# A change to a kernel

A Trainium2 kernel in raw Bass. Each change is traced through the code before it is run; then its result is given, and at the end why.

## The inputs

From the reference program:

~~~python
kernel_name = 'mk_vit_tower_d4_tok_img1024_r4_1d1927'
~~~

The reference program's inputs, by name, type and shape:

~~~text
x: float32 [16, 3, 96, 96]
L0_tok_cls_token: float32 [1, 1, 256]
L0_tok_cls_pos_embedding: float32 [1, 1, 256]
L0_tok_ln1_g: float32 [768]
L0_tok_ln1_b: float32 [768]
L0_tok_W: float32 [768, 256]
L0_tok_bias: float32 [256]
L0_tok_ln2_g: float32 [256]
L0_tok_ln2_b: float32 [256]
L0_attn_Wq: float32 [256, 256]
L0_attn_bq: float32 [256]
L0_attn_Wk: float32 [256, 256]
L0_attn_bk: float32 [256]
L0_attn_Wv: float32 [256, 256]
L0_attn_bv: float32 [256]
L0_attn_Wo: float32 [256, 256]
L0_attn_bo: float32 [256]
L0_attn_Weq: float32 [256, 256]
L0_attn_beq: float32 [256]
L0_attn_Wek: float32 [256, 256]
L0_attn_bek: float32 [256]
L0_attn_amp_w: float32 [16, 256]
L0_attn_amp_b: float32 [16]
L0_attn_ph_w: float32 [16, 256]
L0_attn_ph_b: float32 [16]
L0_attn_mix_w: float32 [16, 16, 16]
L0_attn_mix_b: float32 [16, 16]
L0_attn_ln_g: float32 [256]
L0_attn_ln_b: float32 [256]
L0_ffn_router_weight: float32 [16, 256]
L0_ffn_router_bias: float32 [16]
L0_ffn_gate_up_proj: float32 [16, 256, 512]
L0_ffn_gate_up_bias: float32 [16, 512]
L0_ffn_down_proj: float32 [16, 256, 256]
L0_ffn_down_bias: float32 [16, 256]
L1_attn_wq: float32 [2, 256, 128]
L1_attn_wk: float32 [2, 256, 128]
L1_attn_wv: float32 [2, 256, 128]
L1_attn_wo: float32 [2, 128, 256]
L1_ffn_Wr: float32 [256, 8]
L1_ffn_W1: float32 [8, 256, 352]
L1_ffn_W2: float32 [8, 256, 352]
L1_ffn_W3: float32 [8, 352, 256]
L2_attn_Wq: float32 [256, 256]
L2_attn_bq: float32 [256]
L2_attn_Wk: float32 [256, 256]
L2_attn_bk: float32 [256]
L2_attn_Wv: float32 [256, 256]
L2_attn_bv: float32 [256]
L2_attn_Wo: float32 [256, 256]
L2_attn_bo: float32 [256]
L2_ffn_w_ln1: float32 [256]
L2_ffn_w_ln2: float32 [256]
L2_ffn_W_kvd: float32 [256, 64]
L2_ffn_W_qd: float32 [256, 64]
L2_ffn_W_ku: float32 [64, 128]
L2_ffn_W_qu: float32 [64, 128]
L2_ffn_W_vu: float32 [64, 256]
L2_ffn_W_ropeq: float32 [64, 128]
L2_ffn_W_ropek: float32 [256, 128]
L2_ffn_W_o: float32 [256, 256]
L2_ffn_Wg_s: float32 [256, 256]
L2_ffn_Wu_s: float32 [256, 256]
L2_ffn_Wd_s: float32 [256, 256]
L2_ffn_Wg_r: float32 [7, 256, 256]
L2_ffn_Wu_r: float32 [7, 256, 256]
L2_ffn_Wd_r: float32 [7, 256, 256]
L2_ffn_W_router: float32 [256, 7]
L2_ffn_routing_bias: float32 [7]
L3_attn_in_proj_weight: float32 [768, 256]
L3_attn_in_proj_bias: float32 [768]
L3_attn_out_proj_weight: float32 [256, 256]
L3_attn_out_proj_bias: float32 [256]
L3_ffn_router_w: float32 [8, 256]
L3_ffn_w1: float32 [8, 256, 1024]
L3_ffn_w2: float32 [8, 1024, 256]
~~~

## The kernel

This version passes the check below. Parts that the changes do not touch are left out, as marked.

~~~python
from contextlib import ExitStack
import numpy as np
import concourse.bass as bass
from concourse import mybir
F32 = mybir.dt.float32
F32R = mybir.dt.float32r
U32 = mybir.dt.uint32
ALU = mybir.AluOpType
ACT = mybir.ActivationFunctionType
AX = mybir.AxisListType
P = 128
IMAGES, SEQ, D = 16, 37, 256
GRID, PATCH, CHANNELS = 6, 16, 3
PATCH_DIM = CHANNELS * PATCH * PATCH
TOKENS = IMAGES * SEQ
TILES = -(-TOKENS // P)
PADDED = TILES * P
LAST = TOKENS - (TILES - 1) * P
HALF = TOKENS // 2
Q_COLS = PADDED + 64
KT = D // P
PK = PATCH_DIM // P
HEADS, HD = 16, 16
# ... lines 24 to 26 left out
BLOCKS = -(-HEADS // REP)
BUNCHES, BUNCH = 4, IMAGES // 4
SLOT_HEADS = (0, 6, 12, 1, 7, 13, 2, 8, 14, 3, 9, 15, 4, 10, 5, 11)
PAIR = 64 + SEQ
# ... lines 31 to 43 left out
WEIGHTS = {
# ... lines 45 to 105 left out
    half = 64
# ... lines 107 to 121 left out
    rows = np.zeros((PADDED, D), f)
# ... lines 123 to 150 left out
def ordered(eng, sem, start=0):
    count = [0]
    def signal(ins):
        ins.then_inc(sem, 1)
        count[0] += 1
    def wait():
        eng.wait_ge(sem, start + count[0])
    def link(ins):
        signal(ins)
        wait()
    return link, signal, wait, count
def spread(ap, pattern, shape, **sizes):
    return ap.rearrange(pattern, **sizes).broadcast_to(shape)
def pipeline(eng, total, late, step, first=None):
# ... lines 165 to 174 left out
def build(nc, a, out):
    with ExitStack() as ctx:
        names = set()
        retired = []
        def sb(name, shape, dt=F32, where=ctx):
            return where.enter_context(nc.sbuf_tensor(name, shape, dt))
        def sem(name, where=None):
            assert name not in names
            names.add(name)
            if where is None:
                return ctx.enter_context(nc.semaphore(name))
            retired.append(nc.alloc_semaphore(name))
            return retired[-1]
# ... lines 188 to 191 left out
        ps = ctx.enter_context(nc.psum_tensor("ps", [P, 8, 512], F32))
# ... lines 193 to 198 left out
        x_fm = sb("x_fm", [P, KT, PADDED])
        v_dram = nc.dram_tensor("v_scratch", [PADDED, D], F32).ap()
        vh_dram = nc.dram_tensor("vh_scratch", [PADDED, HEADS * (HD + 1)], F32).ap()
        x_dram = nc.dram_tensor("x_scratch", [PADDED, D], F32).ap()
        def weight(name, k=KT):
            at, width = WEIGHT_AT[name]
            return w_sb[:, at:at + width].rearrange("p (k n) -> p k n", k=k)
# ... lines 206 to 211 left out
        def const(name):
            at, width = CONST_AT[name]
            return const_sb[:, at:at + width]
        ident = const("ident")
        loaded = {n: sem(f"loaded_{n}") for n in [*WEIGHTS, "cols", "tok_rows", "rows", "ident", "consts"]}
        norm = {n: sem(f"norm_{n}") for n in ("chain", "var", "rstd", "normed", "turned", "copied")}
# ... lines 218 to 220 left out
        def stay_awake(pe, count, bank=1):
            for _ in range(count):
                pe.matmul(ps[:, bank, 0:P], ident, ident, start=True, stop=True)
        GROUPS = ((0, 2), (2, 4), (4, TILES))
        def group_stats(dve, link, signal, wait, bufs, src, tiles, s_var, rms=False, parts=1):
# ... lines 226 to 269 left out
        def norm_parts(src, dst, rms=False, scale=None, follow=None, awake=(5, 0, 0, 0), given=False):
# ... lines 271 to 357 left out
        def fetch(sp, name, width, e, u):
            sp.dma_start(expert_w[0][:, u, 0:width], a[name][bass.ds(e, 1), :, :].rearrange("e p n -> p (e n)"))\
                .then_inc(s_w[u], 16)
# ... lines 361 to 390 left out
                    def _(sp):
                        sp.dma_start(w_sb[:, w_at:w_at + half_w], a["weights"][:, w_from:w_from + half_w])\
                            .then_inc(loaded["tok"], 16)
                        for t in range(TILES):
                            patches(sp, t, t % 2 == 0)
                        sp.wait_ge(s_pat[3], 16)
                        sp.wait_ge(s_fm[3], 16)
                        load(sp, "l0")
                        sp.dma_start(row_sb[:, FIRST_ROW:], a["rows"][:, FIRST_ROW:]
                                     .broadcast_to([P, ROW_COLS - FIRST_ROW])).then_inc(loaded["rows"], 16)
                        sp.wait_ge(loaded["l0"], 16)
                        load(sp, "l1")
# ... lines 403 to 467 left out
                        def products(t):
                            pe.wait_ge(s_fm[t], 16)
                            for k in range(PK):
                                pe.matmul(z[t], pat_fm[:, t, k, :], tok_ws[:, k, :], start=(k == 0), stop=False)
# ... lines 472 to 569 left out
        WIDE = 32
# ... lines 571 to 611 left out
        def attend(tag, new, st, placed, ctx_fm, made, out, q_fm, k_fm, eq_fm=None, ek_fm=None, mask=None, mask_op=None, scale=1.0):
# ... lines 613 to 615 left out
            FULL = HEADS * SEQ
            NR = tuple(len(range(g, HEADS, CLASS)) for g in range(BLOCKS))
            FROM = tuple(sum(NR[:g]) * SEQ for g in range(BLOCKS))
            PARTS = ((0, 4), (4, BLOCKS))
            QUAD = HEADS // 4
# ... lines 621 to 898 left out
        def project_attend(tag, layer, new, placed, ctx_fm, out, fms, biases, v_bias, fetch=None, mixing=None, v_fm=None, v_tm=None,
                           mask=None, mask_op=None):
# ... lines 901 to 915 left out
                    sem(f"{tag}_{n}", st) for n in ("unit", "done_a", "done_v", "vout", "pads", "ones", "vd"))
# ... lines 917 to 926 left out
                def target(i):
                    name, m, half = units[i]
                    dst = v_fm if name == "v" else fms[name]
                    return dst[:, m, half * HALF:(half + 1) * HALF], ps[:, banks[i], 0:HALF], col(biases[name], m)
# ... lines 931 to 963 left out
                    def _(dve):
                        dve.wait_ge(loaded["rows"], 16)
                        for t in range(TILES):
                            src = ps[:, 4 + t // 2, (t % 2) * D:(t % 2 + 1) * D]
                            dve.tensor_tensor(v_tm[:, t, :, 0:HD], src.rearrange("p (h d) -> p h d", d=HD),
                                              v_bias.rearrange("p (h d) -> p h d", d=HD), ALU.add).then_inc(s_vout, 1)
                        for i in range(halfway + 1):
                            if on_dve[i]:
                                dst, src, bias = target(i)
                                dve.wait_ge(s_unit, i + 1)
                                dve.tensor_scalar(dst, src, bias, None, ALU.add).then_inc(s_done_v, 1)
                            mixed("dve", dve, i)
                        att["dve_first_keys"](dve)
                        att["dve_steps"](dve)
                        out["dve_norm"](dve)
# ... lines 979 to 1019 left out
                    def _(sp):
                        sp.wait_ge(s_ones, 1)
                        for t in range(TILES):
                            if own_v:
                                sp.wait_ge(s_vout, t + 1)
                            else:
                                mixing["row_tile"](sp, t)
                            sp.dma_start(vh_dram[t * P:(t + 1) * P, :], v_tm[:, t, :, :].rearrange("p h d -> p (h d)"))\
                                .then_inc(s_vd, 16)
                        sp.wait_ge(s_vd, 16 * TILES)
                        placed[4](sp)
                        fetch_behind(att, sp, fetch)
# ... lines 1032 to 1038 left out
                    def _(sp):
                        placed[4](sp)
                    @block.gpsimd
                    def _(pool):
                        att["pool_keys"](pool, 0)
                        att["pool_blank_q"](pool)
                        for n in range(1, BUNCHES):
                            att["pool_keys"](pool, n)
                        att["pool_blank_p"](pool)
                        att["pool_end"](pool)
                        out["pool_ahead"](pool)
                        out["pool_norm"](pool)
                    @block.scalar
                    def _(act):
                        att["act_keys"](act, 1, 0)
                        act.preload_act_table(ACT.Exp)
                        att["act_last_rows"](act)
                        att["act_steps"](act, 0)
                        out["act_norm"](act)
                    @block.tensor
                    def _(pe):
                        stay_awake(pe, 8, 7)
                        att["pe_scores"](pe, 0)
                        att["pe_steps"](pe, 1, lambda pe: None, (0, 6, 4, 0, 0))
                        out["pe_norm"](pe)
                    @block.vector
                    def _(dve):
                        att["dve_first_keys"](dve)
                        att["dve_steps"](dve)
                        out["dve_norm"](dve)
        def project(tag, layer, jobs, v_terms, v_bias=None, v_tm=None, pads=(), between=None, prepare=None, then=None, layers=(), made=True, by_heads=False):
            rot = jobs[0][1] is not None
            swap = jobs[0][1] == "swap"
            both = rot and not swap
            slots = 2 if both else 4
            RING = 4
# ... lines 1075 to 1078 left out
            with ExitStack() as st:
                own_v = v_tm is None
                v_tm = v_tm if v_tm is not None else sb(f"{tag}_v_tm", [P, TILES, HEADS, HD + 1] if by_heads else [P, TILES, D],
                                                       where=st)
                t1 = sb(f"{tag}_rot_a", [P, RING, HALF], where=st)
                t2 = sb(f"{tag}_rot_b", [P, RING, HALF], where=st)
                swapped = sb(f"{tag}_swapped", [P, 2, HALF], where=st) if swap else None
                s_swap = sem(f"{tag}_swap", st)
                s_unit, s_v, s_vout, s_vd, s_pads, s_t, s_sum = (
                    sem(f"{tag}_{n}", st) for n in ("unit", "v", "vout", "vd", "pads", "t", "sum"))
                s_free = [sem(f"{tag}_free{i}", st) for i in range(slots)]
                with nc.Block() as block:
# ... lines 1091 to 1118 left out
                    def _(dve):
# ... lines 1120 to 1132 left out
                        def turned(i, b):
                            (_, _, _, _, cos, sin), _ = units[i]
                            slot = i % slots
                            src = ps[:, slot * 2 + b, 0:HALF] if both else ps[:, slot, 0:HALF]
                            if swap and b:
                                dve.wait_ge(s_swap, 2 * (i + 1))
                                src = swapped[:, i % 2, :]
                            dve.tensor_tensor(
                                (t1, t2)[b][:, i % RING, :].rearrange("p (i j) -> p i j", j=SEQ),
                                src.rearrange("p (i j) -> p i j", j=SEQ),
                                spread((cos, sin)[b], "p (a j) -> p a j", [P, HALF // SEQ, SEQ], a=1), ALU.mult)\
                                .then_inc(s_free[slot] if b else s_t, 1)
                        for i, ((_, _, dst, bias, _, _), half) in enumerate(units):
# ... lines 1146 to 1162 left out
                            elif slot % 2:
                                dve.wait_ge(s_unit, i + 1)
                                dst, src = dst[:, c0:c0 + HALF], ps[:, slot, 0:HALF]
# ... lines 1166 to 1207 left out
                    def _(sp):
                        if own_v:
                            for t in range(TILES):
                                sp.wait_ge(s_vout, t + 1)
                                if by_heads:
                                    sp.wait_ge(s_pads, 1)
                                    sp.dma_start(vh_dram[t * P:(t + 1) * P, :], v_tm[:, t, :, :].rearrange("p h d -> p (h d)"))\
                                        .then_inc(s_vd, 16)
                                else:
                                    sp.dma_start(v_dram[t * P:(t + 1) * P, :], v_tm[:, t, :]).then_inc(s_vd, 16)
                            sp.wait_ge(s_vd, 16 * TILES)
# ... lines 1219 to 1223 left out
        def plain(w_name, dst, bias=None):
            w = weight(w_name)
            return [([(w[:, k, m * P:(m + 1) * P], x_fm[:, k, :]) for k in range(KT)], None, dst[:, m, :],
                     None if bias is None else col(bias, m), None, None) for m in range(KT)]
        def value_terms(w_name):
            return [(weight(w_name)[:, k, :], x_fm[:, k, :]) for k in range(KT)]
        def out_parts(tag, st, ctx_fm, w_name, bias, target, norm_args, places, unread=0, affine=None, to=None):
# ... lines 1231 to 1246 left out
            def pool_ahead(pool):
                if bias is not None:
                    for t in range(TILES):
                        pool.tensor_tensor(target[:, t, :], target[:, t, :], bias, ALU.add).then_inc(s_bias, 1)
# ... lines 1251 to 1253 left out
            def pool_norm(pool):
# ... lines 1255 to 1258 left out
                if to is not None:
                    _, mv, ve, r = stat_bufs["affine"]
                    for g, (t0, t1) in enumerate(GROUPS):
                        pool.wait_ge(s_var, g + 1)
                        half = const("half")[:, 0:t1 - t0]
                        pool.tensor_tensor(r[:, t0:t1], ve[:, t0:t1], half, ALU.pow).then_inc(s_rstd, 1)
                        pool.tensor_tensor(root[:, t0:t1], mv[:, t0:t1, 1], half, ALU.pow).then_inc(s_rstd, 1)
                else:
                    gpsimd(pool)
            def dve_norm(dve):
                link, signal, wait, count = ordered(dve, s_add)
# ... lines 1270 to 1273 left out
                def ready(dve, g):
# ... lines 1275 to 1278 left out
                    else:
# ... lines 1280 to 1283 left out
                        wait()
# ... lines 1285 to 1291 left out
                    wait()
                def direct(dve, link_norm, g):
                    wait()
# ... lines 1295 to 1301 left out
                def first(g):
                    dve.wait_ge(s_mm, GROUPS[g][1])
                    affine_first(dve, link, signal, wait, target, s_var, None if affine is None else affine[0], value, g)
# ... lines 1305 to 1315 left out
        def mix_values(st, v_fm, v_tm):
# ... lines 1317 to 1325 left out
            s_ap, s_mm, s_chain, s_act, s_sup, s_pool = (
                sem(f"mix_{n}", st) for n in ("ap", "mm", "chain", "act", "sup", "pool"))
# ... lines 1328 to 1343 left out
            def scalar(act, i):
                if i == 4:
                    act.wait_ge(s_chain, 1)
# ... lines 1347 to 1349 left out
                    act.activation(sn[:, :, :], ph[:, :, :], ACT.Sin, scale=PI).then_inc(s_act, 1)
                    act.activation(hs[:, :, :], ph[:, :, :], ACT.Sin, scale=PI / 2).then_inc(s_act, 1)
            def vector(dve, i):
# ... lines 1353 to 1359 left out
                if i == FIRST:
                    link = steps["chain"][0]
# ... lines 1362 to 1365 left out
                    for j, trig in enumerate((hs, sn)):
# ... lines 1367 to 1370 left out
                if 0 <= t < TILES:
                    link = steps["chain"][0]
# ... lines 1373 to 1382 left out
            def gpsimd(pool, i):
                t = i - FIRST - 1
                if 0 <= t < TILES:
                    pool.wait_ge(s_sup, t + 1)
                    for j in range(2):
                        if j:
                            pool.wait_ge(s_pool, 2 * t + 1)
                        v = v_tm[:, t, :, 0:HD].rearrange("p (k h) d -> p k h d", k=KT)
                        pool.tensor_tensor(v, v, sup[:, t % 2, :, j, :, :], ALU.add).then_inc(s_pool, 1)
            def row_tile(sp, t):
                sp.wait_ge(s_pool, 2 * (t + 1))
# ... lines 1394 to 1467 stand in the diff
                            signal(dve.tensor_tensor(shifted[:, q, :, :], sc,
# ... lines 1469 to 1509 stand in the diff
            v_bd = sb("l3a_v_bd", [P, 4 * groups, KT, HPT, HD + 1], where=where)
            s_clear, s_clear_v = sem("l3a_clear", where), sem("l3a_clear_v", where)
            ON_DVE, PIECE = 24, 2
            s_placed = [sem(f"l3a_placed{i}", where) for i in range(len(parts))]
            def clear(pool):
                pool.memset(v_bd[:, 0:8, :, :, 0:HD], 0.0).then_inc(s_clear, 1)
                pool.memset(v_bd[:, 8:ON_DVE, :, :, 0:HD], 0.0).then_inc(s_clear, 1)
                pool.tensor_copy(v_bd[:, :, :, :, HD].rearrange("p b k h -> p b (k h)"),
                                 spread(const("vmask16"), "p (a h) -> p a h", [P, 4 * groups, HEADS], a=1))\
# ... lines 1519 to 1522 left out
            def place(sp, which):
                src = v_dram[0:TOKENS, :].rearrange("(s b) (k h d) -> s b k h d", b=SEQ, k=KT, h=HPT)
# ... lines 1525 to 1534 left out
        def attend_across(placed, ctx_fm, out, q_fm, k_fm, scale, fetch):
            S, HALF, QUAD = IMAGES, 2, 4
            tag = "l3a"
            REAL = (5, 8, 8, 8, 8)
            START = tuple(sum(REAL[:n]) for n in range(len(REAL)))
# ... lines 1540 to 1543 left out
            with ExitStack() as st:
                q_st = sb(f"{tag}_q_st", [P, HALF, KT, 4, 32], where=st)
                k_bd = sb(f"{tag}_k_bd", [P, 2, 8, KT, QUAD, S], where=st)
                shifted = sb(f"{tag}_shifted", [P, HEADS, S], where=st)
                top = sb(f"{tag}_top", [P, HEADS], where=st)
                probs = sb(f"{tag}_probs", [P, HEADS * S], where=st)
                p_fm = sb(f"{tag}_p_fm", [P, HALF, KT * 4, 32], where=st)
                recip = sb(f"{tag}_recip", [P, HEADS], where=st)
                ctx_tm = sb(f"{tag}_ctx_tm", [P, HEADS, HD], where=st)
                s_stage, s_kbd_a, s_kbd_v, s_scores, s_shift, s_probs, s_pt, s_pfm, s_av, s_ctx, \
                    s_ct, s_ctfm, s_soft, s_norm, s_zero, s_blank = (sem(f"{tag}_{n}", st) for n in (
# ... lines 1555 to 1565 left out
                with nc.Block() as block:
                    @block.sync
                    def _(sp):
                        place(sp, (1, 2))
                        sp.wait_ge(s_av, STEPS)
                        fetch(sp)
                    @block.gpsimd
                    def _(pool):
                        pool.memset(q_st[:, :, :, :, :], 0.0).then_inc(s_zero, 1)
                        pool.memset(p_fm[:, :, :, :], 0.0).then_inc(s_blank, 1)
                        out["pool_ahead"](pool)
                        out["pool_norm"](pool)
                    @block.scalar
                    def _(act):
                        def stage(n):
                            for a in range(HALF):
                                act.activation(q_st[:, a, :, :, a * S:(a + 1) * S], positions(q_fm, n)[:, :, a:8:2, :],
                                               ACT.Copy).then_inc(s_stage, 1)
                        def keys(n):
                            i0, i1 = REAL[n] - ON_ACT[n], REAL[n]
                            src = positions(k_fm, n)[:, :, i0:i1, :].rearrange("p k b s -> p b k s")
                            for o in range(QUAD):
                                act.activation(k_bd[:, n % 2, i0:i1, :, o, :], src, ACT.Copy,
                                               scale=const("headmask4")[:, o:o + 1]).then_inc(s_kbd_a, 1)
                        def contexts(n):
                            act.wait_ge(s_ct, n + 1)
                            src = ps[:, 7, 0:KT * P].rearrange("p (k b s) -> p k b s", k=KT, b=8)
                            act.activation(positions(ctx_fm, n)[:, :, 0:REAL[n], :], src[:, :, 0:REAL[n], :], ACT.Copy)\
                                .then_inc(s_ctfm, 1)
# ... lines 1595 to 1598 left out
                        for n in range(STEPS):
                            act.wait_ge(s_shift, n + 1)
                            if n >= 1:
                                act.wait_ge(s_pt, n)
                            act.activation(probs[:, :], shifted[:, :, :].rearrange("p h j -> p (h j)"),
                                           ACT.Exp, scale=scale).then_inc(s_probs, 1)
                            if n + 1 < STEPS:
                                act.wait_ge(s_scores, n + 1)
                                stage(n + 1)
                            act.wait_ge(s_pt, n + 1)
                            if n == 0:
                                act.wait_ge(s_blank, 1)
                            else:
                                act.wait_ge(s_av, n)
                            for a in range(HALF):
                                src = ps[:, 4, 0:KT * P].rearrange("p (c r) -> p c r", r=32)
                                act.activation(p_fm[:, a, :, a * S:(a + 1) * S], src[:, :, a * S:(a + 1) * S], ACT.Copy)\
                                    .then_inc(s_pfm, 1)
# ... lines 1617 to 1624 left out
                    def _(pe):
                        def contexts(n):
                            pe.wait_ge(s_ctx, n + 1)
                            if n >= 1:
                                pe.wait_ge(s_ctfm, n)
                            for k in range(KT):
                                mm = pe.transpose(ps[:, 7, k * P:(k + 1) * P],
                                                  ctx_tm[:, k * HPT:(k + 1) * HPT, :].rearrange("p h d -> p (h d)"), ident)
                            mm.then_inc(s_ct, 1)
                        def values(n):
                            pe.wait_ge(s_pfm, HALF * (n + 1))
# ... lines 1636 to 1638 left out
                            else:
                                pe.wait_ge(s_ctx, n)
# ... lines 1641 to 1650 left out
                            mm.then_inc(s_av, 1)
                        stay_awake(pe, 6, 5)
                        for n in range(STEPS):
                            pe.wait_ge(s_stage, HALF * (n + 1))
# ... lines 1655 to 1668 left out
                            mm.then_inc(s_scores, 1)
# ... lines 1670 to 1674 left out
                            pe.wait_ge(s_probs, n + 1)
                            for k in range(KT):
                                mm = pe.transpose(ps[:, 4, k * P:(k + 1) * P], probs[:, k * P:(k + 1) * P], ident)
                            mm.then_inc(s_pt, 1)
# ... lines 1679 to 1684 left out
                        pe.wait_ge(s_ctfm, STEPS)
# ... lines 1686 to 1689 left out
                    def _(dve):
                        scores = ps[:, 0:4, 0:QUAD * S].rearrange("p b (h j) -> p b h j", h=QUAD)
# ... lines 1692 to 1728 left out
                    def _(act):
                        act.activation(lat[:, 0:512], ps[:, 4, 0:512], ACT.Copy).then_inc(s_cp, 1)
                    @block.vector
                    def _(dve):
                        dve.tensor_copy(lat[:, 512:TOKENS], ps[:, 5, 0:TOKENS - 512]).then_inc(s_cp, 1)
                    @block.gpsimd
                    def _(pool):
                        pool.memset(lat[:, TOKENS:], 0.0).then_inc(s_cp, 1)
# ... lines 1737 to 1749 left out
        def column_experts(tag, held, w_in, E, top, H, R, gu_by, dn_by, after, ahead=(), bias=None, dense=None, source=None,
# ... lines 1751 to 1754 left out
            YS = 3
# ... lines 1756 to 1762 left out
            CE = E + E % 2
# ... lines 1764 to 1768 left out
            with ExitStack() as st:
                lg = sb(f"{tag}_lg", [P, TILES, E], where=st)
                red = sb(f"{tag}_red", [P, TILES], where=st)
                probs = sb(f"{tag}_probs", [P, TILES, E], where=st)
# ... lines 1773 to 1839 left out
                    sem(f"{tag}_r{n}", st) for n in ("chain", "raw", "exp", "tables", "zero", "pad", "chosen", "cnt",
                                                     "expert", "in", "marks", "hits", "sums", "rows", "to", "xd"))
# ... lines 1842 to 2399 left out
        def chunked_experts():
            E, top = L3_E, L3_TOP
            RING, ROWS = 4, 4
# ... lines 2403 to 2411 left out
            with ExitStack() as st:
# ... lines 2413 to 2417 left out
                scores = sb("l3_scores", [P, top, TILES, E], where=st)
# ... lines 2419 to 2439 left out
                s_mm, s_chain, s_tables, s_zero, s_chosen, s_cnt, s_in, s_marks, s_hits, s_sums, s_rows, s_to, s_xd, s_e, s_idx = (
                    sem(f"l3r_{n}", st) for n in ("mm", "chain", "tables", "zero", "chosen", "cnt", "in", "marks", "hits",
                                                  "sums", "rows", "to", "xd", "e", "idx"))
# ... lines 2443 to 2448 left out
                s_diag, s_sum, s_add, s_out = (sem(f"l3b_{n}", st) for n in ("diag", "sum", "add", "out"))
# ... lines 2450 to 2464 left out
                with nc.Block() as block:
                    @block.sync
                    def _(sp):
                        def fetch_expert(n):
                            w, s_here, _ = w_slot(n)
                            sp.dma_start(w[:, 0:width], a["l3_experts"][n, :, :]).then_inc(s_here, 16)
                        sp.dma_start(x_dram.rearrange("(t p) d -> p t d", p=P), xn[:, :, :]).then_inc(s_xd, 16)
                        for n in range(2, E):
                            if n >= RING:
                                sp.wait_ge(s_down, 2 * (n - RING + 1))
                            fetch_expert(n)
                        finish(sp, range(0, TILES, 2))
                        sp.wait_ge(s_out, 16 * TILES)
# ... lines 2478 to 2559 left out
                    def _(act):
                        for i, table in enumerate(("before", "ones")):
                            act.activation(tables[:, i, :], const(table), ACT.Copy).then_inc(s_tables, 1)
                        act.wait_ge(s_idx, 1)
                        act.activation(share[:, 1, :], share[:, 1, :], ACT.Exp).then_inc(s_e, 1)
                        act.preload_act_table(ACT.Gelu)
                        for e in range(E):
                            for j in range(MT // 2):
                                act.wait_ge(s_up, e * 4 + j + 1)
                                if e >= 2 and j == 0:
                                    act.wait_ge(s_down, 2 * (e - 1))
                                act.activation(hid[:, e % 2, 2 * j:2 * j + 2, :].rearrange("p i c -> p (i c)"),
                                               ps[:, 1 + j, 0:2 * CHUNK], ACT.Gelu).then_inc(s_hid, 1)
                        finish(act, range(1, TILES, 2))
                    @block.vector
                    def _(dve):
                        link, signal, wait, count = ordered(dve, s_chain)
# ... lines 2577 to 2586 left out
                        wait()
# ... lines 2588 to 2591 left out
                        total = ps[:, 6, TILES * E:(TILES + 1) * E]
# ... lines 2593 to 2665 left out
                        for t in range(TILES):
                            dve.wait_ge(s_sum, t + 1)
# ... lines 2668 to 2706 left out
        def fetch_l3(sp):
            for u in range(2):
                fetch(sp, "l3_experts", l3_width, u, u)
# ... lines 2710 to 2712 left out
        with ExitStack() as st:
# ... lines 2714 to 2719 left out
            with ExitStack() as st2:
                q_fm, eq_fm, ek_fm = (sb(f"l0_{n}", [P, KT, Q_COLS], where=st2) for n in ("q_fm", "eq_fm", "ek_fm"))
                k_fm = sb("l0_k_fm", [P, KT, PADDED], where=st2)
                v_fm = room[:, 20480:20480 + KT * PADDED].rearrange("p (k c) -> p k c", k=KT)
                v_tm = sb("l0_v_tm", [P, TILES, HEADS, HD + 1], where=st2)
                new = carver(room[:, :])
                placed = placed_values("l0a", new, st2)
                mixing = mix_values(st2, v_fm, v_tm)
                out_l0 = out_parts("l0o", st2, x_fm, "l0_o", row("l0_bo"), xn,
                                   (h, xn, False, None, logits_of(weight("l0_router")), (8, 3, 3, 2)), STEPPED, 30,
                                   affine=(row("l0_ln_g"), row("l0_ln_b")))
                project_attend("l0a", "l0", new, placed, x_fm, out_l0, {"q": q_fm, "k": k_fm, "eq": eq_fm, "ek": ek_fm},
                               {"v": "l0_bv", "q": "l0_bq", "k": "l0_bk", "eq": "l0_beq", "ek": "l0_bek"}, row("l0_bv"),
                               fetch=bring_l0, mixing=mixing, v_fm=v_fm, v_tm=v_tm, mask=const("decay"))
            column_experts("l0e", (l0_w, s_l0w, 16), "l0_experts", L0_E, L0_TOP, D, 64, ("dve",), ("act",), after="l1",
                           bias=row("l0_rb"), held_down=s_l0d, biases=a["l0_biases"], down_b=w_sb[0:L0_E, at:at + D])
        recycle()
        with ExitStack() as st1:
            l1_w = sb("l1_w", [P, L1_E, 2 * KT * L1_HID + L1_PAD // P * D], where=st1)
            s_l1w = sem("l1_w", st1)
            def bring_l1(sp):
                by_image(sp, v_img, 1, (s_vimg,), ((0, IMAGES),))
# ... lines 2742 to 2758 stand in the diff
        st0 = ExitStack()
        l2_w, s_l2w = sb("l2_w", [P, L2_E, 3 * KT * D], where=st0), sem("l2_w", st0)
        def bring_later(sp):
            load(sp, "l3")
            sp.dma_start(l2_w[:, :, :], a["l2_experts"].rearrange("e p n -> p e n")).then_inc(s_l2w, 16)
        x0n = sb("mla_x0n", [P, TILES, D], where=st0)
        with ExitStack() as st:
            q_fm = sb("l2_q_fm", [P, KT, Q_COLS], where=st)
            k_fm, ctx_fm = (sb(f"l2_{n}", [P, KT, PADDED], where=st) for n in ("k_fm", "ctx_fm"))
            placed = placed_values("l2a", maker(st), st)
            out_l2 = out_parts("l2o", st, ctx_fm, "l2_o", row("l2_bo"), h, (h, x0n, True, "w_ln1", latents_of(weight("mla_lat"))),
                               STEPPED, 4, to=xn)
            project_attend("l2a", "l2", None, placed, ctx_fm, out_l2, {"q": q_fm, "k": k_fm}, {"q": "l2_bq", "k": "l2_bk"},
                           row("l2_bv"), fetch=bring_later, mask=const("sparse"), mask_op=ALU.mult)
        with ExitStack() as st:
            lat = sb("mla_lat_fm", [P, PADDED], where=st)
            q_fm = sb("mla_q_fm", [P, KT, Q_COLS], where=st)
            k_fm, ctx_fm = (sb(f"mla_{n}", [P, KT, PADDED], where=st) for n in ("k_fm", "ctx_fm"))
            placed = placed_values("mlaa", maker(st), st)
            latents("mlal", lat)
            one = {n: weight(f"mla_{n}", 1)[:, 0, :] for n in ("q", "qrot", "k_lat", "v")}
            jobs = []
            for m in range(KT):
                f = slice(m * P, (m + 1) * P)
                jobs.append(([(one["q"][:, f], lat)], [(one["qrot"][:, f], lat)], q_fm[:, m, :], None,
                             const("cos2"), const("sin2")))
                jobs.append(([(one["k_lat"][:, f], lat)] + [(weight("mla_k")[:, k, f], x_fm[:, k, :]) for k in range(KT)],
                             [(weight("mla_krot")[:, k, f], x_fm[:, k, :]) for k in range(KT)], k_fm[:, m, :], None,
                             const("cos2"), const("sin2")))
            project("mlap", "mla", jobs, [(one["v"], lat)], pads=(q_fm[:, :, TOKENS:],), prepare=placed[3], made=False, by_heads=True)
            out_mla = out_parts("mlao", st, ctx_fm, "mla_o", None, xn,
                                (xn, x0n, True, "w_ln2", logits_of(weight("mla_router")), (8, 3, 3, 2)), STEPPED)
            attend_alone("mlaa", None, placed, ctx_fm, out_mla, q_fm, k_fm, const("causal")[:, 0:2 * SEQ], ALU.add)
# ... lines 2792 to 2797 left out
        with ExitStack() as st:
            q_fm = sb("l3_q_fm", [P, KT, Q_COLS], where=st)
            k_fm, ctx_fm = (sb(f"l3_{n}", [P, KT, PADDED], where=st) for n in ("k_fm", "ctx_fm"))
# ... lines 2801 to 2833 left out
    for hd in range(HEADS):
# ... lines 2835 to 2927 left out
~~~

## The check

Each version is built for the chip and then run in the instruction-level simulator with its race detector on. The run must end, and the outputs must be finite and agree with the reference within bounds. A version can fail by a data race, a semaphore race, a deadlock, NaN or inf, wrong values, a read of memory that it has not written, or a refusal by the build. The simulator fills memory that was never written with NaN and refuses most reads of bytes that still belong to an earlier tile.

## Change 1, to the kernel above

~~~diff
--- before.py
+++ after.py
@@ -1394,74 +1394,139 @@
             def bank_free(pe, bank):
                 pe.wait_ge(s_sup, 1 if bank == 4 else max(t for t in range(TILES) if 5 + t % 3 == bank) + 1)
             return {"pe": tensor, "act": scalar, "dve": vector, "pool": gpsimd, "row_tile": row_tile, "bank_free": bank_free}
-        def attend_wide(replica, ctx_fm, out, q_fm, k_fm, scale):
+        def project_wide(v_img, s_vimg, ctx_fm, out, q_fm, k_fm, scale, fetch):
             pairs = IMAGES // 2
             units = pairs * KT
+            RING, SLOTS = 4, 4
+            JOBS = [(name, m, half) for name in ("q", "k") for half in range(2) for m in range(KT)]
+            SCORE_BANK, TURN_BANK, VALUE_BANK = (7, 6), (4, 5, 2, 3), (0, 1, 0, 1)
+            cos, sin = const("cos1"), const("sin1")
             with ExitStack() as st:
-                v_img, s_v = replica
+                v_tm = sb("l1_v_tm", [P, TILES, D], where=st)
+                t1, t2 = (sb(f"l1_rot_{n}", [P, RING, HALF], where=st) for n in "ab")
+                swapped = sb("l1_swapped", [P, 2, HALF], where=st)
                 shifted = sb("l1_shifted", [P, 2, units // 2, SEQ], where=st)
                 top = sb("l1_top", [P, 2, units // 2], where=st)
                 total = sb("l1_total", [P, units], where=st)
                 p_fm = sb("l1_p_fm", [P, units, PAIR], where=st)
                 ctx_tm = sb("l1_ctx_tm", [P, pairs, D], where=st)
-                s_scores, s_chain, s_probs, s_pt, s_pfm, s_av, s_ctx, s_ct, s_ctfm, s_total = (
-                    sem(f"l1_{n}", st) for n in ("scores", "chain", "probs", "pt", "pfm", "av", "ctx",
-                                                 "ct", "ctfm", "total"))
+                s_unit, s_vout, s_vd, s_pads, s_by_cos, s_swap, s_by_sin, s_sum, \
+                    s_scores, s_chain, s_probs, s_pt, s_pfm, s_av, s_ctx, s_ct, s_ctfm = (
+                        sem(f"l1_{n}", st) for n in (
+                            "unit", "vout", "vd", "pads", "by_cos", "swap", "by_sin", "sum",
+                            "scores", "chain", "probs", "pt", "pfm", "av", "ctx", "ct", "ctfm"))
+                def target(i):
+                    name, m, half = JOBS[i]
+                    return {"q": q_fm, "k": k_fm}[name][:, m, half * HALF:(half + 1) * HALF]
+                def by_position(ap):
+                    return ap.rearrange("p (i j) -> p i j", j=SEQ)
+                def over_images(table):
+                    return spread(table, "p (a j) -> p a j", [P, HALF // SEQ, SEQ], a=1)
                 with nc.Block() as block:
                     @block.tensor
                     def _(pe):
-                        for q in range(2):
+                        pe.wait_ge(loaded["l1"], 16)
+                        for i, (name, m, half) in enumerate(JOBS):
+                            if i >= SLOTS:
+                                pe.wait_ge(s_by_cos, i - SLOTS + 1)
+                                pe.wait_ge(s_swap, 2 * (i - SLOTS + 1))
+                            for k in range(KT):
+                                mm = pe.matmul(ps[:, i % SLOTS, 0:HALF], weight(f"l1_{name}")[:, k, m * P:(m + 1) * P],
+                                               x_fm[:, k, half * HALF:(half + 1) * HALF], start=(k == 0), stop=(k == KT - 1))
+                            mm.then_inc(s_unit, 1)
+                        def scores(q):
+                            pe.wait_ge(s_sum, (6, 8)[q])
                             for p in range(4 * q, 4 * q + 4):
                                 for hd in range(KT):
                                     for s in range(2):
                                         c = (2 * p + s) * SEQ
                                         mm = pe.matmul(
-                                            ps[64 * s:64 * s + 64, q, ((p % 4) * 2 + hd) * SEQ:((p % 4) * 2 + hd + 1) * SEQ],
+                                            ps[64 * s:64 * s + 64, SCORE_BANK[q],
+                                               ((p % 4) * 2 + hd) * SEQ:((p % 4) * 2 + hd + 1) * SEQ],
                                             q_fm[:, hd, c:c + 64], k_fm[:, hd, c:c + SEQ], start=True, stop=True)
                             mm.then_inc(s_scores, 1)
-                        for b in range(4):
-                            if b in (0, 2):
-                                stay_awake(pe, 3, 7)
-                            pe.wait_ge(s_probs, b // 2 + 1)
+                        def turned(b):
                             for i in range(4):
                                 n = 4 * b + i
-                                mm = pe.transpose(ps[0:SEQ, 2 + b, i * P:(i + 1) * P],
-                                                  shifted[:, n // 8, n % 8, :], ident)
+                                mm = pe.transpose(ps[0:SEQ, TURN_BANK[b], i * P:(i + 1) * P], shifted[:, n // 8, n % 8, :], ident)
                             mm.then_inc(s_pt, 1)
-                        pe.wait_ge(s_v, 2 * 16)
-                        for b in range(4):
+                        def values(b):
                             pe.wait_ge(s_pfm, b + 1)
+                            if b >= 2:
+                                pe.wait_ge(s_ctx, b - 1)
                             for i in range(4):
                                 n = 4 * b + i
                                 for s in range(2):
                                     rows = 64 if s == 0 else SEQ
-                                    mm = pe.matmul(ps[64 * s:64 * s + rows, (6 + b) % 8, i * P:(i + 1) * P],
+                                    mm = pe.matmul(ps[64 * s:64 * s + rows, VALUE_BANK[b], i * P:(i + 1) * P],
                                                    p_fm[0:SEQ, n, 64 * s:64 * s + rows],
                                                    v_img[0:SEQ, 2 * (n // 2) + s, (n % 2) * P:(n % 2 + 1) * P],
                                                    start=True, stop=True)
                             mm.then_inc(s_av, 1)
+                        def contexts(b):
+                            pe.wait_ge(s_ctx, b + 1)
+                            for i in range(4):
+                                n = 4 * b + i
+                                mm = pe.transpose(ps[:, TURN_BANK[b], i * P:i * P + PAIR],
+                                                  ctx_tm[0:PAIR, n // 2, (n % 2) * P:(n % 2 + 1) * P],
+                                                  ident[0:PAIR, 0:PAIR])
+                            mm.then_inc(s_ct, 1)
                         def products(b, tiles):
                             pe.wait_ge(s_ctfm, 2 * (b + 1))
                             for t in tiles:
                                 out["pe_product"](pe, t)
-                        for b in range(4):
-                            pe.wait_ge(s_ctx, b + 1)
-                            for i in range(4):
-                                n = 4 * b + i
-                                mm = pe.transpose(ps[:, 2 + b, i * P:i * P + PAIR],
-                                                  ctx_tm[0:PAIR, n // 2, (n % 2) * P:(n % 2 + 1) * P],
-                                                  ident[0:PAIR, 0:PAIR])
-                            mm.then_inc(s_ct, 1)
-                            if b:
-                                products(b - 1, (b - 1,))
+                        pe.wait_ge(s_vout, TILES)
+                        pe.wait_ge(s_pads, 2)
+                        scores(0)
+                        stay_awake(pe, 5, 4)
+                        scores(1)
+                        pe.wait_ge(s_probs, 1)
+                        turned(0)
+                        turned(1)
+                        pe.wait_ge(s_vimg, 2 * 16)
+                        pe.wait_ge(s_by_cos, len(JOBS))
+                        pe.wait_ge(s_swap, 2 * len(JOBS))
+                        values(0)
+                        pe.wait_ge(s_probs, 2)
+                        turned(2)
+                        turned(3)
+                        values(1)
+                        values(2)
+                        contexts(0)
+                        values(3)
+                        contexts(1)
+                        products(0, (0,))
+                        contexts(2)
+                        products(1, (1,))
+                        contexts(3)
+                        products(2, (2,))
                         products(3, (3, 4))
                         out["pe_norm"](pe)
                     @block.vector
                     def _(dve):
+                        def by_cos(i):
+                            dve.wait_ge(s_unit, i + 1)
+                            if i >= RING:
+                                dve.wait_ge(s_sum, i - RING + 1)
+                            dve.tensor_tensor(by_position(t1[:, i % RING, :]), by_position(ps[:, i % SLOTS, 0:HALF]),
+                                              over_images(cos), ALU.mult).then_inc(s_by_cos, 1)
+                        def by_sin(i):
+                            dve.wait_ge(s_swap, 2 * (i + 1))
+                            dve.tensor_tensor(by_position(t2[:, i % RING, :]), by_position(swapped[:, i % 2, :]),
+                                              over_images(sin), ALU.mult).then_inc(s_by_sin, 1)
+                        last = len(JOBS) - 1
+                        by_cos(0)
+                        for i in range(1, len(JOBS)):
+                            by_cos(i)
+                            by_sin(i - 1)
+                        by_sin(last)
+                        dve.wait_ge(s_by_cos, last + 1)
+                        dve.wait_ge(s_by_sin, last + 1)
+                        dve.tensor_tensor(target(last), t1[:, last % RING, :], t2[:, last % RING, :], ALU.add).then_inc(s_sum, 1)
                         link, signal, wait, count = ordered(dve, s_chain)
                         for q in range(2):
                             dve.wait_ge(s_scores, q + 1)
-                            sc = ps[:, q, 0:8 * SEQ].rearrange("p (n j) -> p n j", j=SEQ)
+                            sc = ps[:, SCORE_BANK[q], 0:8 * SEQ].rearrange("p (n j) -> p n j", j=SEQ)
                             link(dve.tensor_tensor(sc, sc, spread(const("causal")[:, 2 * SEQ:], "p (a j) -> p a j",
                                                                         [P, 8, SEQ], a=1), ALU.add))
                             link(dve.tensor_reduce(top[:, q, :], sc, AX.X, ALU.max))
@@ -1469,41 +1534,72 @@
                                                            spread(top[:, q, :], "p (n o) -> p n o", [P, 8, SEQ], o=1),
                                                            ALU.subtract))
                         for q in range(2):
+                            half = total[:, 8 * q:8 * q + 8]
                             dve.wait_ge(s_probs, q + 1)
-                            signal(dve.tensor_reduce(total[:, 8 * q:8 * q + 8], shifted[:, q, :, :], AX.X, ALU.add))
-                        wait()
-                        link(dve.reciprocal(total[:, :], total[:, :]))
-                        for b in range(4):
-                            dve.wait_ge(s_av, b + 1)
-                            dve.tensor_tensor(
-                                ctx_tm[0:PAIR, 2 * b:2 * b + 2, :].rearrange("p a (h d) -> p (a h) d", h=KT),
-                                ps[0:PAIR, (6 + b) % 8, :].rearrange("p (n d) -> p n d", n=4),
-                                spread(total[0:PAIR, 4 * b:4 * b + 4], "p (n o) -> p n o", [PAIR, 4, P], o=1),
-                                ALU.mult).then_inc(s_ctx, 1)
+                            link(dve.tensor_reduce(half, shifted[:, q, :, :], AX.X, ALU.add))
+                            link(dve.reciprocal(half, half))
+                            for b in (2 * q, 2 * q + 1):
+                                dve.wait_ge(s_av, b + 1)
+                                dve.tensor_tensor(
+                                    ctx_tm[0:PAIR, 2 * b:2 * b + 2, :].rearrange("p a (h d) -> p (a h) d", h=KT),
+                                    ps[0:PAIR, VALUE_BANK[b], :].rearrange("p (n d) -> p n d", n=4),
+                                    spread(total[0:PAIR, 4 * b:4 * b + 4], "p (n o) -> p n o", [PAIR, 4, P], o=1),
+                                    ALU.mult).then_inc(s_ctx, 1)
                         out["dve_norm"](dve)
                     @block.gpsimd
                     def _(pool):
+                        pool.memset(q_fm[:, :, TOKENS:], 0.0).then_inc(s_pads, 1)
+                        pool.memset(ctx_fm[:, :, TOKENS:], 0.0).then_inc(s_pads, 1)
+                        for i in range(len(JOBS) - 1):
+                            pool.wait_ge(s_by_cos, i + 1)
+                            pool.wait_ge(s_by_sin, i + 1)
+                            pool.tensor_tensor(target(i), t1[:, i % RING, :], t2[:, i % RING, :], ALU.add).then_inc(s_sum, 1)
                         out["pool_ahead"](pool)
                         out["pool_norm"](pool)
                     @block.scalar
                     def _(act):
+                        def value_out(t):
+                            act.activation(v_tm[:, t, :], ps[:, 4 + t // 2, (t % 2) * D:(t % 2 + 1) * D], ACT.Copy)\
+                                .then_inc(s_vout, 1)
+                        def swap(i):
+                            act.wait_ge(s_by_cos, i + 1)
+                            if i >= 2:
+                                act.wait_ge(s_by_sin, i - 1)
+                            for low, high in ((0, 64), (64, 0)):
+                                act.activation(swapped[low:low + 64, i % 2, :], ps[high:high + 64, i % SLOTS, 0:HALF],
+                                               ACT.Copy).then_inc(s_swap, 1)
+                        for t in range(3):
+                            value_out(t)
+                        swap(0)
+                        value_out(3)
+                        swap(1)
+                        value_out(4)
+                        for i in range(2, len(JOBS)):
+                            swap(i)
                         for q in range(2):
                             act.wait_ge(s_chain, 3 * (q + 1))
                             act.activation(shifted[:, q, :, :], shifted[:, q, :, :], ACT.Exp, scale=scale)\
                                 .then_inc(s_probs, 1)
-                        for b in range(4):
-                            act.wait_ge(s_pt, b + 1)
-                            act.activation(p_fm[0:SEQ, 4 * b:4 * b + 4, :],
-                                           ps[0:SEQ, 2 + b, :].rearrange("p (n r) -> p n r", n=4)[:, :, 0:PAIR],
-                                           ACT.Copy).then_inc(s_pfm, 1)
+                            for b in (2 * q, 2 * q + 1):
+                                act.wait_ge(s_pt, b + 1)
+                                act.activation(p_fm[0:SEQ, 4 * b:4 * b + 4, :],
+                                               ps[0:SEQ, TURN_BANK[b], :].rearrange("p (n r) -> p n r", n=4)[:, :, 0:PAIR],
+                                               ACT.Copy).then_inc(s_pfm, 1)
                         for b in range(4):
                             act.wait_ge(s_ct, b + 1)
                             for p in range(2):
-                                src = ps[:, 2 + b, p * 2 * P:(p + 1) * 2 * P].rearrange("p (k s j) -> p k s j", k=KT, s=2)
+                                src = ps[:, TURN_BANK[b], p * 2 * P:(p + 1) * 2 * P].rearrange("p (k s j) -> p k s j", k=KT, s=2)
                                 c = (2 * b + p) * 2 * SEQ
                                 act.activation(ctx_fm[:, :, c:c + 2 * SEQ].rearrange("p k (s j) -> p k s j", s=2),
                                                src[:, :, :, 0:SEQ], ACT.Copy).then_inc(s_ctfm, 1)
                         out["act_norm"](act)
+                    @block.sync
+                    def _(sp):
+                        for t in range(TILES):
+                            sp.wait_ge(s_vout, t + 1)
+                            sp.dma_start(v_dram[t * P:(t + 1) * P, :], v_tm[:, t, :]).then_inc(s_vd, 16)
+                        sp.wait_ge(s_vd, 16 * TILES)
+                        fetch(sp)
         def placed_across(where):
             groups, S = L3_GROUPS, IMAGES
             parts = ((0, 5), (5, 21), (21, SEQ))
@@ -2742,17 +2838,11 @@
                 sp.dma_start(l1_w[:, :, :], a["l1_experts"].rearrange("e p n -> p e n")).then_inc(s_l1w, 16)
             with ExitStack() as st:
                 q_fm, k_fm, ctx_fm = (sb(f"l1_{n}", [P, KT, PADDED], where=st) for n in ("q_fm", "k_fm", "ctx_fm"))
-                jobs = []
-                for w, dst in (("l1_q", q_fm), ("l1_k", k_fm)):
-                    for terms, _, d, _, _, _ in plain(w, dst):
-                        jobs.append((terms, "swap", d, None, const("cos1"), const("sin1")))
                 v_img, s_vimg = sb("l1_v_img", [P, IMAGES, D], where=st), sem("l1_vimg", st)
-                project("l1p", "l1", jobs, value_terms("l1_v"), pads=(q_fm[:, :, TOKENS:], ctx_fm[:, :, TOKENS:]),
-                        then=bring_l1)
                 out_l1 = out_parts("l1o", st, ctx_fm, "l1_o", None, h,
                                    (h, xn, False, None, logits_of(weight("l1_router")), (6, 3, 3, 2)),
-                                   ((6, 0), (6, D), (7, 0), (7, D), (4, 0)))
-                attend_wide((v_img, s_vimg), ctx_fm, out_l1, q_fm, k_fm, 1.0 / P)
+                                   ((7, 0), (7, D), (6, 0), (6, D), (4, 0)))
+                project_wide(v_img, s_vimg, ctx_fm, out_l1, q_fm, k_fm, 1.0 / P, bring_l1)
             column_experts("l1e", (l1_w, s_l1w, 16), "l1_experts", L1_E, 2, L1_HID, 32, ('dve', 'dve', 'sp'), ('dve', 'dve', 'act'), after="l2",
                            ahead=("l2", "mla"), diag_in=w_sb[:, FIRST_COLS:])
         recycle()
~~~

### Trace

1. Hunks in order.
- Hunk 1 (`attend_wide` becomes `project_wide`): the projection of l1's q and k is folded into the attention block. New SBUF: `v_tm`, `t1`, `t2`, `swapped`. Semaphores `s_unit`, `s_vout`, `s_vd`, `s_pads`, `s_by_cos`, `s_swap`, `s_by_sin`, `s_sum` arrive; `s_total` goes.
- PE: eight jobs in banks 0-3, scores in banks 7 and 6, turns in 4, 5, 2, 3, values in 0, 1, 0, 1.
- DVE: `by_cos`, `by_sin`, the last rotary add, then softmax and contexts with `total` per half. Pool: two pad memsets, seven adds. ACT: `value_out`, `swap`, then exp and copies. SP: `v_dram` stores, then `fetch`.
- Hunk 2: `DVE` softmax tail, reciprocal per half, `VALUE_BANK`.
- Hunk 3: the `project` call goes, the places of `out_l1` swap banks 6 and 7, and `project_wide` gets `bring_l1`.

2. V in banks 4-6. `value_out(t)` reads `ps[:, 4 + t // 2, ...]` with no wait, and the new PE code makes no V product. Who writes those bytes? The old call left `made=True` at its default, whereas `mlap` passes `made=False`. `project_attend` likewise reads `ps[:, 4 + t // 2, (t % 2) * D:...]` on DVE with only a wait for `rows`. The preceding block is `column_experts("l0e", ..., after="l1")`. V therefore appears to be made before this block; the line that makes it is left out. PE first touches bank 4 or above after `pe.wait_ge(s_vout, TILES)`, so V is not overwritten.

3. PE slots. Jobs are 0: q half 0 m0; 1: q half 0 m1; 2, 3: q half 1; 4, 5: k half 0; 6, 7: k half 1. Job 4 reuses bank 0 after `s_by_cos` 1 and `s_swap` 2, job 7 reuses bank 3 after 4 and 8. Both readers of the bank are covered. ACT's `swap(i)` waits for `s_by_cos` i+1, so DVE and ACT do not read one bank together, which the Trainium skill's PSUM page names as a collision. Closed.

4. Rings. `swap(i)` reuses `swapped[i % 2]` after `s_by_sin` i-1, which covers job i-2. `by_cos(4)` waits for `s_sum` 1, `by_cos(7)` for 4. `by_sin(7)` writes `t2` slot 3 behind `by_cos(7)` on DVE, so the add of job 3 has finished reading. Can job 7's own DVE increment satisfy these? No, it is issued after all of them. The `t1`/`t2` reuse holds.

5. Progress. DVE at i=1 runs `by_cos(1)`, then `by_sin(0)`, which needs `swap(0)`; that needs `by_cos(0)` and three V copies. At i=4 `by_cos(4)` needs Pool's add 0, which needs `by_cos` 1 and `by_sin` 1, already done. At i=7 it needs add 3, whose `by_sin(3)` ran at i=4. No cycle.

6. `s_sum` at PE. Incrementers: Pool `for i in range(len(JOBS) - 1)`, jobs 0 to 6, one each, in order; and DVE `tensor_tensor(target(last), ...)` `.then_inc(s_sum, 1)` for job 7. Waiter: `pe.wait_ge(s_sum, (6, 8)[q])`. What does `scores(0)` need? Pairs 0-3 have c up to 7·37 = 259, so q is read up to column 323, past 296: q of both halves (jobs 0-3), and k of half 0 (jobs 4, 5). The value 6 intends jobs 0 to 5.

7. Can 6 be reached otherwise? DVE's last add waits for `s_by_cos` 8 and `s_by_sin` 8, both DVE's own counts. Its chain back to Pool is `by_cos(7)`: `dve.wait_ge(s_sum, i - RING + 1)` = 4, so it proves only adds 0-3. Add 5 on Pool waits for `s_by_cos` 6 and `s_by_sin` 6; nothing makes DVE wait for it. With adds 0-4 finished and job 7 finished on DVE, `s_sum` is 5 + 1 = 6 while add 5 is still to write `k_fm[:, 1, 0:296]`.

8. Does another wait in front of `scores(0)` cover add 5? PE has waited for `s_vout` 5, which ACT raises, and `s_pads` 2, which comes before Pool's adds. PE's own job 7 waited for `s_by_cos` 4 and `s_swap` 8. None implies Pool's add 5. So the wait for 6 can be met by {0..5} or {0..4, 7}, and in the second case `scores(0)` reads keys not yet written. The Trainium skill says the engines are ordered only through semaphores, so DVE may run ahead of Pool. `scores(1)` waits for 8, all increments, and is sound.

9. Softmax and values. DVE's `link` and `signal` counts reach 3 and 6, which ACT waits for; the chain is raised by DVE only. The reduce and reciprocal of `half` are each linked. `turned(2)` writes bank 2 after PE's `s_by_cos` 8 and `s_swap` 16. `values(2)` reuses bank 0 after `s_ctx` 1 and `values(3)` bank 1 after `s_ctx` 2. `contexts(b)` rewrites the turn bank after `values(b)` waited for `s_pfm` b+1. These hold.

10. ACT order: for q=0 it does exp, then p_fm for b = 0, 1, and PE issues `turned(0)` and `turned(1)` after `s_probs` 1; `scores(1)` precedes and needs no exp. DVE's b = 0, 1 needs `values(0)` and `values(1)`. `values(1)` follows the wait for `s_probs` 2, which ACT raises after p_fm 0 and 1. No cycle.

11. Products. Tile 0 goes to bank 7, whose scores DVE read long before; tiles 2, 3 to bank 6; tile 4 to bank 4 after `s_ctfm` 8. Each b gives 148 tokens, so tile 0 (128), 1 (256 of 296) and 2 (384 of 444) are covered. The pads of `q_fm` and `ctx_fm` are set before `s_pads` 2; the largest q column is 555 + 64 = 619, inside 640.

12. SP and space. The `v_dram` stores wait for `s_vout`, and `fetch` follows `s_vd` 80. `v_img` is then read after `s_vimg` 32, the count previously used. New co-resident bytes are 5120 + 9472 + 2368 = 16960 per partition; the total cannot be formed from the printed lines. Operands are legal: Pool touches only SBUF, and matmul and transpose outputs go to PSUM.

13. Weighing. The one fault found is the shared `s_sum`: Pool and DVE raise it unordered, and PE waits for a middle value. It is present in the ordering whatever the schedule, while wrong scores would need DVE to overtake Pool. A detector that judges waits by their possible increments should meet it at `pe.wait_ge(s_sum, 6)`. The data race on `k_fm` follows from the same cause and ranks second; lack of space is a lesser risk. The forecast is a semaphore race.

Verdict before the run: it fails with a semaphore race (chance of passing: 13 in 100).

### Result

The version failed with a semaphore race.

~~~text
SemaphoreRace: DVE (I-6125) increments semaphore 134:l1_sum from 7 to 8 and is not ordered after PE (I-5909)'s wait for it >= 6, which can be met by Pool (I-6212) (incremented it to 5), Pool (I-6215) (incremented it to 6) and also by Pool (I-6212) (incremented it to 5) and this update: on hardware the wait may pass after either.
~~~

## Trying a fix

Steps 6 to 8 found this fault. DVE (I-6125) is job 7's add; Pool (I-6212) and (I-6215) are the adds of jobs 4 and 5. PE (I-5909) is the wait for 6 in `scores(0)`. DVE's increment must be ordered after Pool's sixth.

~~~diff
--- before.py
+++ after.py
@@ -1523,4 +1523,5 @@
                         dve.wait_ge(s_by_cos, last + 1)
                         dve.wait_ge(s_by_sin, last + 1)
+                        dve.wait_ge(s_sum, last - 1)
                         dve.tensor_tensor(target(last), t1[:, last % RING, :], t2[:, last % RING, :], ALU.add).then_inc(s_sum, 1)
                         link, signal, wait, count = ordered(dve, s_chain)
~~~

With `last` equal to 7, DVE waits for six increments, which only Pool can supply because DVE's own comes later. PE's 6 then means jobs 0 to 5, and its 8 still needs all. Pool's add 5 needs only `by_cos` and `by_sin` increments already issued on DVE, so no cycle arises. No space or semaphore is added. The remaining risk is a fault in the left-out lines that the semaphore race hid. Chance of passing: 85 in 100.

The patched version passed the check.

The run confirms that six Pool increments ahead of DVE's add satisfy the race detector; the patched version was not run on a chip. The patch cures the fault. It gives up overlap of job 7's add with those of jobs 4 and 5. The try's "must be ordered after Pool's sixth" is too strong: a separate semaphore for DVE's add, with `scores(1)` waiting for 7 and for that one, needs no such order.

## Why change 1 failed

The rule behind the message: an increment that a wait is not meant to count, but that could help to meet it, races unless it is ordered after that wait or after the increments that the wait counts.

Before the change `attend_wide` had no wait on the rotary adds: its block came after the `project` call, which made q and k in a block of its own.

A chip could be harmed: the engines are ordered only by semaphores (the Trainium skill's architecture overview), so `scores(0)` could read `k_fm[:, 1, 0:296]` before add 5 writes it. This was not run.

The trace in hindsight. The forecast was right. Steps 6 to 8 decided it, and they hold: the set {0..4, 7} in step 7 is the second way that the message prints, and step 8 found no other wait covering add 5.

Step 2 rested on a left-out line for who makes V, and step 12 could form no space total. The patched version keeps `value_out` and the same buffers, so the simulator and the build accept both. It also ran to the end, in line with steps 5 and 10, with one more wait on DVE. The race on `k_fm` that step 13 ranks second has the same cause; the patched version does not have it.

To carry over. When two engines raise one semaphore, check each wait for a value below the total: list every set of increments that can reach it, and ask whether each increment that the wait is not meant to count is ordered after the wait or after the increments that it counts.
